# A change to a kernel

A Trainium2 kernel in raw Bass. Each change is traced through the code before it is run; then its result is given, and at the end why.

## The inputs

From the reference program:

~~~python
kernel_name = 'mk_adj_preln_d2_adj_r2_1492f6'
_drawn_inputs = setup_inputs
def setup_inputs(seed: int=0):
    np.random.seed(seed)
    _w = jnp.asarray
    def _rec_inputs():
        import jax
        import jax.numpy as jnp
        _gk = jax.random.key(seed)
        x = -0.0005207 + 1.001 * jax.random.normal(jax.random.fold_in(_gk, 1), (8192, 128), jnp.float32)
        _a = jax.random.bernoulli(jax.random.fold_in(_gk, 2), 0.000244141, (8192, 8192))
        _a = jnp.logical_or(_a, jnp.swapaxes(_a, -1, -2))
        _a = jnp.logical_or(_a, jnp.eye(8192, dtype=bool))
        _af = _a.astype(jnp.float32)
        adj = _af
        return (x, adj)
    x, adj = _rec_inputs()
    def _L0_gnn_setup():
        import jax, jax.numpy as jnp
        import numpy as np
        NEG_INF = -9000000000000000.0
        ALPHA = 0.2
        key = jax.random.key(seed)
        ks = jax.random.split(key, 8)
        N, F = (4096, 128)
        h = jax.random.normal(ks[0], (N, F), dtype=jnp.float32)
        adj = jax.random.randint(ks[1], (N, N), 0, 2).astype(jnp.float32)
        W = jax.random.normal(ks[2], (F, F), dtype=jnp.float32) * 0.05
        a = jax.random.normal(ks[3], (2 * F, 1), dtype=jnp.float32) * 0.05
        w_ih = jax.random.normal(ks[4], (3 * F, F), dtype=jnp.float32) * 0.05
        w_hh = jax.random.normal(ks[5], (3 * F, F), dtype=jnp.float32) * 0.05
        b_ih = jax.random.normal(ks[6], (3 * F,), dtype=jnp.float32) * 0.05
        b_hh = jax.random.normal(ks[7], (3 * F,), dtype=jnp.float32) * 0.05
        return {'h': h, 'adj': adj, 'W': W, 'a': a, 'w_ih': w_ih, 'w_hh': w_hh, 'b_ih': b_ih, 'b_hh': b_hh}
    _L0_gnn_all = _L0_gnn_setup()
    _L0_gnn_in = {k: v for k, v in _L0_gnn_all.items() if k in ('W', 'a', 'w_ih', 'w_hh', 'b_ih', 'b_hh')}
    del _L0_gnn_all
    def _L1_gnn_setup():
        import jax, jax.numpy as jnp
        import numpy as np
        N_NODES = 8192
        D_FEAT = 128
        key = jax.random.key(seed)
        k1, k2, k3 = jax.random.split(key, 3)
        x = jax.random.normal(k1, (N_NODES, D_FEAT), dtype=jnp.float32)
        adj_matrix = jax.random.uniform(k2, (N_NODES, N_NODES), dtype=jnp.float32) / N_NODES
        W = jax.random.normal(k3, (D_FEAT, D_FEAT), dtype=jnp.float32) / np.sqrt(D_FEAT)
        b = jnp.zeros((D_FEAT,), dtype=jnp.float32)
        return {'x': x, 'adj_matrix': adj_matrix, 'W': W, 'b': b}
    _L1_gnn_all = _L1_gnn_setup()
    _L1_gnn_in = {k: v for k, v in _L1_gnn_all.items() if k in ('W', 'b')}
    del _L1_gnn_all
    return {'x': x, 'adj': adj, 'L0_gnn_W': _L0_gnn_in['W'], 'L0_gnn_a': _L0_gnn_in['a'], 'L0_gnn_w_ih': _L0_gnn_in['w_ih'], 'L0_gnn_w_hh': _L0_gnn_in['w_hh'], 'L0_gnn_b_ih': _L0_gnn_in['b_ih'], 'L0_gnn_b_hh': _L0_gnn_in['b_hh'], 'L1_gnn_W': _L1_gnn_in['W'], 'L1_gnn_b': _L1_gnn_in['b']}
def setup_inputs(seed=0):
    import zlib
    import numpy as np
    out = dict(_drawn_inputs(seed))
    spreads = {'L1_gnn_b': (0.0, 0.1)}
    factors = {'L0_gnn_a': 8.0, 'L0_gnn_b_hh': 4.693}
    for name, (base, spread) in spreads.items():
        noise = np.random.default_rng([zlib.crc32(name.encode()), seed]).standard_normal(out[name].shape)
        drawn = base * np.exp(spread * noise) if base else spread * noise
        out[name] = jnp.asarray(drawn.astype(out[name].dtype))
    for name, factor in factors.items():
        out[name] = (out[name] * factor).astype(out[name].dtype)
    return out
~~~

## The kernel

This version passes the check below. Parts that the changes do not touch are left out, as marked.

~~~python
from contextlib import ExitStack
import concourse.bass as bass
from concourse import mybir
N = 8192
F = 128
P = 128
NT = N // P
CH = 2048
NC = N // CH
GC = 512
NG = N // GC
GPC = CH // GC
# ... lines 13 to 16 left out
SLOPE = 0.2
# ... lines 18 to 20 left out
NS = NT // 2
HALF = N // 2
PLANES = 16
GROUPS = N // PLANES
# ... lines 25 to 30 left out
ROWW = F + 3
# ... lines 32 to 35 left out
FINE = 3072.0
# ... lines 37 to 49 left out
AX = mybir.AxisListType
def graph_layers(nc, xb, adj, w, wt, a, w_ih, w_hh, wiht, whht, b_ih, b_hh, w1, w1t, b1, out):
    outer = ExitStack()
    with outer:
# ... lines 54 to 57 left out
        edge_lists(nc, sem, q_out, redo, xb, adj, w, wt, a, wiht, whht, b_ih, b_hh, w1t, b1, out)
# ... lines 59 to 66 left out
def edge_lists(nc, sem, q_out, redo, xb, adj, w, wt, a, wiht, whht, b_ih, b_hh, w1t, b1, out):
    ctx = ExitStack()
    with ctx:
# ... lines 70 to 73 left out
        X = [sb(f"X{b}", [P, HALF]) for b in range(4)]
        H = sb("H", [P, NT, F])
        WG = sb("WG", [P, NT, ROWW])
        ATF = sb("ATF", [P, 4 * CAP])
        JK = sb("JK", [P, 1024])
# ... lines 79 to 93 left out
        onesb = sb("onesb", [P, P], bf16)
        ident = sb("ident", [P, P])
        identh = sb("identh", [P, P], f16)
        lessb = sb("lessb", [P, P], bf16)
        ones = sb("ones", [P, P])
        wext = sb("wext", [P, F + 2])
        BB = sb("BB", [P, 4 * F])
        DW = sb("DW", [P, PLANES, P], bf16)
        GROW = sb("GROW", [P, GROUPS], bf16)
# ... lines 103 to 139 left out
        SHL = sb("SHL", [P, NT, 2])
        WS = sb("WS", [P, NT])
# ... lines 142 to 146 left out
        kt = sb("kt", [P, 4])
        odd = sb("odd", [P, 4])
        bad = sb("bad", [P, 10])
# ... lines 150 to 153 left out
        hTq = [ATF[:, 512 * b:512 * (b + 1)] for b in range(4)]
# ... lines 155 to 172 left out
        z0, z1 = JK[:, 740:740 + NT], JK[:, 804:804 + NT]
        dmb = JK[:, 870:870 + P]
# ... lines 175 to 180 left out
        ht_d = nc.dram_tensor("h_columns", [P, N], f32).ap()
# ... lines 182 to 189 left out
        V = bank[0:2]
# ... lines 191 to 198 left out
        GP = ps("GP", 1024)
        GQ = ps("GQ")
        TGh = TG[:, 0:256].bitcast(f16).rearrange("p (k f) -> p k f", f=256)
        GP3 = GP[:, :].rearrange("p (t f) -> p t f", f=512)
# ... lines 203 to 208 left out
        p_tr, p_ht, p_wh, p_ev = sem("p_tr"), sem("p_ht"), sem("p_wh"), sem("p_ev")
        p_hout, p_htout, p_tab = sem("p_hout"), [sem(f"p_hto{b}") for b in range(4)], sem("p_tab")
        p_dm, p_dmt, p_k, p_self, p_exp, p_gw, p_bb, p_flag = (
            sem(n) for n in ("p_dm", "p_dmt", "p_k", "p_self", "p_exp", "p_gw", "p_bb", "p_flag"))
# ... lines 213 to 229 left out
            if value > 0:
                eng.wait_ge(s, value)
# ... lines 232 to 240 stand in the diff
                for q in range(8):
                    sp.dma_start(H[:, q * 8:(q + 1) * 8, :], xb[:, q * 8:(q + 1) * 8, :]).then_inc(p_x[q], 16)
                def x_load(h):
                    t = h // 2
                    if h >= 4:
                        n = place(h - 4)
                        if n is None:
                            sp.wait_ge(c_half, h - 3)
                            sp.wait_ge(g_dx, (h - 4) // 2 + 1)
# ... lines 250 to 261 stand in the diff
                bias_row(BH, b_hh[0:2 * F])
                sp.wait_ge(p_con, 1)
# ... lines 264 to 270 stand in the diff
                    if k > 0:
                        sp.wait_ge(p_ev, k)
                        sp.wait_ge(p_one, 2)
                        sp.dma_start(tab_t[:, 4 * k - 4:4 * k, :], WG[:, 4 * k - 4:4 * k, :]).then_inc(p_tab, 16)
                sp.wait_ge(p_ev, 16)
                sp.dma_start(tab_t[:, 60:64, :], WG[:, 60:64, :]).then_inc(p_tab, 16)
                sp.wait_ge(p_hout, 128)
                for b in range(4):
                    sp.wait_ge(p_htout[b], 64)
                def rows_load(q):
                    u = q % 2
                    wait(sp, d_upd, 4 * (q - 1))
                    wait(sp, g_hl, q - 1)
                    if q == 0:
                        sp.wait_ge(p_gw, 3)
                        sp.wait_ge(p_wa, 1)
                    sp.dma_start(XT[u].rearrange("p (t f) -> p t f", f=F), xb[:, 2 * q:2 * q + 2, :]).then_inc(r_in[u], 16)
                    sp.dma_start(HS[u].rearrange("p (t f) -> p t f", f=F), h_d[:, 2 * q:2 * q + 2, :]).then_inc(r_in[u], 16)
                    sp.dma_start(HT[u], ht_d[:, q * 256:(q + 1) * 256]).then_inc(r_in[u], 16)
                def g_store(q):
                    sp.wait_ge(a_g, q + 1)
# ... lines 292 to 306 stand in the diff
                        sp.wait_ge(c_half, 2 * NT)
                        sp.wait_ge(g_dx, NT)
# ... lines 309 to 313 left out
                    sp.dma_start(X[k % 4][:, :], adj[t * P:(t + 1) * P, (k % 2) * HALF:(k % 2 + 1) * HALF]).then_inc(
# ... lines 315 to 325 left out
            def _(pool):
                nc.gpsimd.memset(B1[:, :], 0.0).then_inc(p_con, 1)
                nc.gpsimd.memset(ident[:, :], 0.0).then_inc(p_id, 1)
                nc.gpsimd.memset(ones[:, :], 1.0)
                nc.gpsimd.memset(epst, EPS)
                nc.gpsimd.memset(half, -0.5)
                nc.gpsimd.memset(onesb[:, :], 1.0).then_inc(p_one, 1)
                pool.wait_ge(p_id, 1)
                nc.gpsimd.affine_select(out=ident[:, :], in_=ident[:, :], compare_op=ALU.not_equal, fill=1.0,
                                        base=0, pattern=[[-1, P]], channel_multiplier=1).then_inc(p_id, 1)
                nc.gpsimd.memset(WG[:, :, F + 2:F + 3], 1.0).then_inc(p_one, 1)
# ... lines 337 to 347 left out
                nc.gpsimd.memset(GROW[:, :], 0.0).then_inc(p_con, 1)
                deviation(2)
                for b in range(PLANES):
                    nc.gpsimd.tensor_scalar(DW[:, b, :], ident[:, :], 2.0 ** (LOWBITS + b), None, ALU.mult).then_inc(p_con, 1)
                    if b == 8:
                        deviation(3)
                nc.gpsimd.tensor_scalar(lessb[:, :], ident[:, :], -1.0, None, ALU.mult).then_inc(p_con, 1)
# ... lines 355 to 361 left out
                nc.gpsimd.affine_select(out=TRI[:, :], in_=ones[:, :], compare_op=ALU.is_gt, fill=0.0, base=0,
                                        pattern=[[1, P]], channel_multiplier=-1).then_inc(p_con, 1)
                nc.gpsimd.affine_select(out=BID[:, :], in_=ident[:, :], compare_op=ALU.not_equal, fill=-1.0, base=1,
                                        pattern=[[-1, P]], channel_multiplier=1).then_inc(p_con, 1)
                nc.gpsimd.tensor_copy(identh[:, :], ident[:, :]).then_inc(p_con, 1)
# ... lines 367 to 373 left out
                nc.gpsimd.tensor_tensor(GW[:, 1, :, :], wrawv, GW[:, 0, :, :], ALU.subtract).then_inc(p_gw, 1)
# ... lines 375 to 387 left out
                                g_e[q % 3], 16)
                def deviation_2(q):
# ... lines 390 to 396 stand in the diff
                        pool.wait_ge(x_in[h % 4], (h // 4 + 1) * 16)
                        block = X[h % 4][:, at:at + P]
# ... lines 399 to 405 left out
                    nc.gpsimd.tensor_tensor(DX[q % 2][:, u, :], block, DW[:, t // 4, :], ALU.mult).then_inc(g_dx, 1)
                def hidden_low(q):
                    pool.wait_ge(a_hh, q + 1)
                    nc.gpsimd.tensor_tensor(HH[:, 1, :], HT[q % 2], HH[:, 0, :], ALU.subtract).then_inc(g_hl, 1)
# ... lines 410 to 419 stand in the diff
                        gather(n - 1)
                for u in range(2):
# ... lines 422 to 432 left out
            def _(act):
# ... lines 434 to 440 left out
                act.dma_start(w1T[:, :], w1t).then_inc(wt_in, 16)
                def column(k):
# ... lines 443 to 448 stand in the diff
                        WG[:, k * 4:k * 4 + 4, 0:F + 2].rearrange("p (b t) f -> p b t f", t=2),
                        A3[k % 2][:, :, 0:2 * (F + 2)].rearrange("p b (t f) -> p b t f", f=F + 2),
                        ACT.Copy).then_inc(p_ev, 1)
                for q in range(8):
# ... lines 453 to 458 left out
                    if q > 0:
                        features(2 * q - 1)
                    column(2 * q + 1)
                    features(2 * q)
                features(15)
                act.wait_ge(p_self, 6)
                nc.scalar.activation(WS[:, :], z0, ACT.Exp).then_inc(p_exp, 1)
                def nonzeros(h):
                    n = place(h)
                    if n is None:
                        return
                    act.wait_ge(x_in[h % 4], (h // 4 + 1) * 16)
                    if n == 0:
                        act.wait_ge(p_hout, 128)
                    wait(act, a_nz, n)
                    nc.scalar.activation(J8, Xu[h % 4], ACT.Sign, accum_out=NZ[:, h:h + 1]).then_inc(a_nz, 1)
                def offsets(q):
                    act.wait_ge(o_pe, q + 1)
                    wait(act, m_pe, q - 1)
                    if q < 2:
                        act.wait_ge(p_con, CONSTS)
                        act.wait_ge(p_self, 7)
                    nc.scalar.activation(M[q % 2][:, :, SLOTS:SLOTS + 1].rearrange("p u c -> p (u c)"), OFFP, ACT.Copy)
                    nc.scalar.activation(M[q % 2][:, :, SLOTS + 2:SLOTS + 4], SHL[:, 2 * q:2 * q + 2, :], ACT.Copy).then_inc(
# ... lines 483 to 489 left out
                def edge_weights(q):
                    act.wait_ge(d_att, 3 * q + 3)
                    wait(act, d_oh, q - 1)
                    nc.scalar.activation(WE[q % 2][:, :], DF[:, :], ACT.Exp).then_inc(a_w, 1)
                def hidden_high(q):
                    act.wait_ge(r_in[q % 2], (q // 2 + 1) * 48)
                    wait(act, g_pe, q)
                    nc.scalar.activation(HH[:, 0, :], HT[q % 2], ACT.Copy).then_inc(a_hh, 1)
                def gate_bias(q):
                    wait(act, d_tmp, 2 * q)
                    if q == 0:
                        act.wait_ge(p_flag, 2)
                        act.wait_ge(p_bb, 2)
                    nc.scalar.activation(GP3[:, :, :], BB[:, :].rearrange("p (o f) -> p o f", o=1).to_broadcast(
                        [P, 2, 4 * F]), ACT.Copy).then_inc(a_bias, 1)
                def attended_high(q):
                    act.wait_ge(d_nrm, 2 * q + 1)
                    wait(act, t_pe, q)
                    for u in range(2):
                        ins = nc.scalar.activation(hpp[:, 0, u * F:(u + 1) * F], AG3[:, u, 0:F], ACT.Copy,
                                                   scale=rden[:, 2 * q + u:2 * q + u + 1])
                    ins.then_inc(a_hi, 1)
                def attended_columns(q):
                    act.wait_ge(t_pe, q + 1)
                    wait(act, g_pe, q)
                    nc.scalar.activation(hpT[:, :, :], TGh, ACT.Copy).then_inc(a_hp, 1)
                def gate_values(q):
                    act.wait_ge(g_pe, q + 1)
                    wait(act, d_upd, 4 * q)
                    nc.scalar.activation(rz[:, :, :], GP3[:, :, F:3 * F], ACT.Tanh, scale=0.5 / WSCALE).then_inc(a_rz, 1)
                def candidate(q):
                    act.wait_ge(d_tmp, 2 * q + 2)
                    nc.scalar.activation(nn[:, :, :], tmp[:, :, :], ACT.Tanh, scale=1.0 / WSCALE).then_inc(a_nn, 1)
                def normed_columns(q):
                    act.wait_ge(n_pe, q + 1)
                    wait(act, j_pe, q)
                    nc.scalar.activation(h2T[:, :], GQ[:, 256:512], ACT.Relu).then_inc(a_h2, 1)
                def rows_out(q):
                    act.wait_ge(j_pe, q + 1)
                    wait(act, g_out[q % 2], 16 * (q // 2))
# ... lines 530 to 564 stand in the diff
                    nc.scalar.activation(J8, Xu[k % 4], ACT.Sign, accum_out=NZ[:, h:h + 1]).then_inc(a_nz, 1)
            @block.vector
            def _(dve):
# ... lines 568 to 580 left out
                def normalised(q):
# ... lines 582 to 585 left out
                    for t in range(q * 8, q * 8 + BY_DVE):
                        ins = nc.vector.tensor_scalar(H[:, t, :], H[:, t, :], mvx[:, t, 0:1], rsx[:, t:t + 1], ALU.subtract,
# ... lines 588 to 592 left out
                for q in range(8):
# ... lines 594 to 596 left out
                    if q == 0:
                        dve.wait_ge(p_wa, 1)
                        nc.vector.tensor_copy(wext[:, 0:2], GP[:, 0:2]).then_inc(p_ab, 1)
                    if q == 3:
                        dve.wait_ge(p_con, 3)
                        nc.vector.memset(GROW[0:1, :], -TOP).then_inc(p_con, 1)
                        nc.vector.memset(GROW[32:33, 256:512], 256.0).then_inc(p_con, 1)
                        for k in range(2):
                            nc.vector.tensor_copy(GROW[64:65, 256 * k:256 * k + 256], IOT[64:65, 0:256]).then_inc(p_con, 1)
# ... lines 606 to 628 left out
                def decode(q):
# ... lines 630 to 635 left out
                    nc.vector.tensor_scalar(GI[:, :, :], KI[:, :, :], GROUPS - 1, None, ALU.bitwise_and).then_inc(d_dec, 1)
                    nc.vector.tensor_scalar(TI[:, :, :], KI[:, :, :], LOWBITS, None, ALU.arith_shift_right).then_inc(d_dec, 1)
                    dve.wait_ge(d_dec, at + 2)
                    nc.vector.tensor_scalar(GG[:, :, :], GI[:, :, :], 1.0 - 127.0 * GROUPS, None, ALU.add).then_inc(d_dec, 1)
                    dve.wait_ge(d_dec, at + 3)
                    nc.vector.tensor_scalar(r0, TI[:, :, :], TOP / GROUPS, None, ALU.add).then_inc(d_dec, 1)
# ... lines 642 to 645 left out
                    nc.vector.tensor_tensor(r1, r0, PW[:, :, :], ALU.subtract).then_inc(d_dec, 1)
# ... lines 647 to 669 left out
                    nc.vector.tensor_reduce(DEG[:, 2 * q:2 * q + 2], VL[:, :, :], AX.X, ALU.add).then_inc(d_dec, 1)
                def compare(q):
                    dve.wait_ge(a_off, q + 1)
                    wait(dve, e_pe, q - 1)
                    if q == 0:
                        dve.wait_ge(p_con, CONSTS)
                        for b in range(4):
                            dve.wait_ge(p_htout[b], 64)
# ... lines 678 to 683 left out
                def select(q):
# ... lines 685 to 689 left out
                    nc.vector.tensor_tensor(KK[:, :], POSC[:, :], col(SLOTS), ALU.subtract).then_inc(d_sel, 1)
# ... lines 691 to 697 left out
                    nc.vector.tensor_reduce(J1[:, :], PR[:, :, :], AX.X, ALU.add).then_inc(d_sel, 1)
# ... lines 699 to 703 left out
                    nc.vector.tensor_reduce(SS[q % 2][:, :], EX[:, :, SLOTS + 2:SLOTS + 4], AX.X, ALU.add).then_inc(d_sel, 1)
                    dve.wait_ge(d_sel, at + 8)
                    nc.vector.tensor_scalar(ZM[:, :], SS[q % 2][:, :], kt[:, 2:3], None, ALU.add).then_inc(d_sel, 1)
                    dve.wait_ge(d_sel, at + 9)
                    nc.vector.scalar_tensor_tensor(LRM[q % 2][:, :], ZM[:, :], SLOPE, ZM[:, :], ALU.mult, ALU.max).then_inc(
                        d_sel, 1)
                def scores(q):
                    dve.wait_ge(g_e[q % 3], (q // 3 + 1) * 160)
                    wait(dve, a_w, q)
                    dve.wait_ge(d_sel, 10 * q + 10)
                    nc.vector.tensor_tensor(ZE[:, :], SS[q % 2][:, :],
                                            GB[q % 3][:, :, 1:2].rearrange("p e c -> p (e c)"), ALU.add).then_inc(d_att, 1)
                    dve.wait_ge(d_att, 3 * q + 1)
                    nc.vector.scalar_tensor_tensor(ZE[:, :], ZE[:, :], SLOPE, ZE[:, :], ALU.mult, ALU.max).then_inc(d_att, 1)
                    dve.wait_ge(d_att, 3 * q + 2)
                    nc.vector.tensor_tensor(DF[:, :], ZE[:, :], LRM[q % 2][:, :], ALU.subtract).then_inc(d_att, 1)
                def onehot(q):
                    wait(dve, ag_pe, q - 1)
                    if q == 0:
                        dve.wait_ge(p_exp, 1)
# ... lines 724 to 735 left out
                def attended_scale(q):
                    dve.wait_ge(ag_pe, q + 1)
                    nc.vector.reciprocal(rden[:, 2 * q:2 * q + 2], AG3[:, :, F:F + 1].rearrange("p u f -> p (u f)")).then_inc(
                        d_nrm, 1)
                def attended_low(q):
                    dve.wait_ge(a_hi, q + 1)
                    for u in range(2):
                        ins = nc.vector.scalar_tensor_tensor(hpp[:, 1, u * F:(u + 1) * F], AG3[:, u, 0:F],
                                                             rden[:, 2 * q + u:2 * q + u + 1],
                                                             hpp[:, 0, u * F:(u + 1) * F], ALU.mult, ALU.subtract)
                    ins.then_inc(d_nrm, 1)
                def gate_sum(q):
                    dve.wait_ge(a_rz, q + 1)
                    wait(dve, a_nn, q)
                    nc.vector.scalar_tensor_tensor(tmp[:, :, :], rz[:, :, 0:F], 1.0, GP3[:, :, 3 * F:4 * F], ALU.add,
                                                   ALU.mult).then_inc(d_tmp, 1)
                    dve.wait_ge(d_tmp, 2 * q + 1)
                    nc.vector.scalar_tensor_tensor(tmp[:, :, :], tmp[:, :, :], 0.5, GP3[:, :, 0:F], ALU.mult,
                                                   ALU.add).then_inc(d_tmp, 1)
                def update(q):
# ... lines 756 to 761 left out
                    nc.vector.scalar_tensor_tensor(x1v, HS[u].rearrange("p (t f) -> p t f", f=F), 0.0, nn[:, :, :],
                                                   ALU.max, ALU.subtract).then_inc(d_upd, 1)
# ... lines 764 to 780 left out
                def normed(q):
                    dve.wait_ge(g_rs, q + 1)
                    wait(dve, n_pe, q)
                    for t in range(2):
                        ins = nc.vector.tensor_scalar(h2n[:, t * F:(t + 1) * F], X1[q % 2][:, t * F:(t + 1) * F],
                                                      mv[:, t, 0:1], rstd[:, t:t + 1], ALU.subtract, ALU.mult)
                    ins.then_inc(d_h2, 1)
                def own_rows(q):
                    dve.wait_ge(a_g, q + 1)
                    dve.wait_ge(ag_pe, q + 1)
                    for u in range(2):
                        t = 2 * q + u
# ... lines 793 to 820 stand in the diff
                    if 0 <= n - 1 < NS:
# ... lines 822 to 853 stand in the diff
                    wait(dve, l_pe, t - 3)
                    for e in range(KT5):
# ... lines 856 to 864 left out
                def late_ones(k):
# ... lines 866 to 868 left out
                    nc.vector.tensor_scalar(Y[0][:, :], X[k % 4][:, :], 1.0, 0.0, ALU.is_equal, ALU.add, saturate=False,
                                            accum_out=ON[:, k:k + 1]).then_inc(d_on, 1)
                def examine():
                    nc.vector.tensor_reduce(bad[:, 2:3], rden[:, :], AX.X, ALU.max).then_inc(k_v, 1)
                    nc.vector.tensor_tensor(bad[:, 5:6], kt[:, 2:3], bad[:, 5:6], ALU.subtract).then_inc(k_v, 1)
                    nc.vector.tensor_reduce(bad[:, 0:1], END[:, :], AX.X, ALU.max).then_inc(k_v, 1)
# ... lines 875 to 878 left out
                    nc.vector.tensor_reduce(bad[:, 1:2], JK[:, 0:6 * F], AX.X, ALU.max).then_inc(k_v, 1)
                def tally():
                    dve.wait_ge(a_nz, 2 * NT)
                    nc.vector.tensor_reduce(odd[:, 0:1], NZ[:, :], AX.X, ALU.add).then_inc(k_v, 1)
                    nc.vector.tensor_reduce(odd[:, 1:2], DEG[:, :], AX.X, ALU.add).then_inc(k_v, 1)
                    nc.vector.tensor_reduce(odd[:, 2:3], DG[:, :], AX.X, ALU.add).then_inc(k_v, 1)
                    if unseen:
# ... lines 886 to 888 left out
                        nc.vector.tensor_tensor(ON3, NZ3, ON3, ALU.subtract).then_inc(k_v, 1)
# ... lines 890 to 892 left out
                    nc.vector.tensor_tensor(odd[:, 0:1], odd[:, 0:1], odd[:, 1:2], ALU.subtract).then_inc(k_v, 1)
                    dve.wait_ge(k_v, 11)
                    nc.vector.tensor_tensor(odd[:, 0:1], odd[:, 0:1], odd[:, 2:3], ALU.subtract).then_inc(k_v, 1)
                    nc.vector.tensor_reduce(odd[:, 1:2], ON[:, :], AX.X, ALU.add).then_inc(k_v, 1)
                def judge():
                    dve.wait_ge(k_pe, 1)
                    nc.vector.tensor_reduce(bad[:, 3:4], GP[:, 0:1], AX.X, ALU.max).then_inc(k_v, 1)
                    nc.vector.tensor_reduce(bad[:, 4:5], GP[:, P:2 * P], AX.X, ALU.max).then_inc(k_v, 1)
                    nc.vector.tensor_reduce(bad[:, 6:7], GP[:, 1:2], AX.X, ALU.max).then_inc(k_v, 1)
                    dve.wait_ge(k_v, 16)
                    nc.vector.tensor_scalar(bad[:, 7:8], bad[:, 0:1], float(CAP), None, ALU.is_le).then_inc(k_v, 1)
                    limits = ((1, WMOST), (2, 2.0 ** 24), (3, 0.5), (4, WNORM), (5, SPREAD), (6, 0.5))
                    for n, (at, limit) in enumerate(limits):
                        dve.wait_ge(k_v, 17 + n)
                        nc.vector.scalar_tensor_tensor(bad[:, 7:8], bad[:, at:at + 1], limit, bad[:, 7:8], ALU.is_le,
                                                       ALU.mult).then_inc(k_v, 1)
                    dve.wait_ge(k_v, 23)
                    nc.vector.tensor_scalar(bad[:, 8:9], bad[:, 7:8], 0.5, None, ALU.is_lt).then_inc(k_v, 1)
# ... lines 911 to 928 left out
            def _(pe):
                pe.wait_ge(w_in, 64)
                nc.tensor.matmul(GP[:, 0:2], wtt, acol, start=True, stop=True).then_inc(p_wa, 1)
                def weighted(k):
                    pe.wait_ge(p_ht, k + 1)
                    wait(pe, p_ev, k - 1)
                    for b in range(2):
                        for d in range(2):
                            at = d * (F + 2)
                            i = (b * 2 + d) * F
                            ins = nc.tensor.matmul(bank[(2 * k + b) % 4][:, at:at + F + 2], hTq[k % 4][:, i:i + F],
# ... lines 940 to 943 left out
                for k in range(16):
# ... lines 945 to 947 left out
                    wait(pe, p_ht, k - 1)
                    for t in range(4):
                        ins = nc.tensor.transpose(TP[k % 2][:, t * F:(t + 1) * F], H[:, k * 4 + t, :], ident[:, :])
                    ins.then_inc(p_tr, 1)
# ... lines 952 to 965 stand in the diff
                    if d == 0:
                        wait(pe, d_top, 4 * (t - 2) + 1)
                    if n is None:
                        pe.wait_ge(x_in[h % 4], (h // 4 + 1) * 16)
                    else:
# ... lines 971 to 977 stand in the diff
                        pe.wait_ge(g_dx, t + 1)
                        at = t % 4 * P
                        nc.tensor.matmul(V[u][:, at:at + P], lessb[:, :], DX[t // 2 % 2][:, u, :], start=False, stop=False,
                                         skip_group_check=True)
                        nc.tensor.matmul(V[u], onesb[:, :], GROW[:, :], start=False, stop=True,
                                         skip_group_check=True).then_inc(c_v, 1)
                def prefix(q):
                    pe.wait_ge(d_dec, 18 * q + 18)
                    wait(pe, d_sel, 10 * (q - 1) + 8)
                    for u in range(2):
                        nc.tensor.matmul(DGP[:, u:u + 1], DX[q % 2][:, u, :], onesb[:, 0:1], start=True, stop=True)
                    nc.tensor.matmul(OFFP, TRI[:, :], DEG[:, 2 * q:2 * q + 2], start=True, stop=True).then_inc(o_pe, 1)
                def differences(q):
                    pe.wait_ge(a_dg, q + 1)
                    nc.tensor.matmul(DMP, BID[:, :], M[q % 2][:, :, :].rearrange("p u c -> p (u c)"), start=True,
                                     stop=True).then_inc(m_pe, 1)
                def expand(q):
                    pe.wait_ge(a_dm, q + 1)
                    pe.wait_ge(d_cmp, q + 1)
                    for u in range(2):
                        for e in range(KT5):
                            ins = nc.tensor.matmul(EX[:, KT5 * u + e, :], AT[q % 2][:, u, e * P:(e + 1) * P],
                                                   DMS[q % 2][:, u, :], start=True, stop=True)
                    ins.then_inc(e_pe, 1)
                def aggregate(q):
                    pe.wait_ge(d_oh, q + 1)
                    wait(pe, d_nrm, 2 * q)
                    for u in range(2):
                        nc.tensor.matmul(AG3[:, u, :], SD[q % 2][:, u, :], WG[:, 2 * q + u, 2:F + 3], start=True, stop=False)
                        for e in range(KT5 * u, KT5 * (u + 1)):
                            ins = nc.tensor.matmul(AG3[:, u, :], SW[q % 2][:, e, :], GB[q % 3][:, e, 2:F + 3], start=False,
                                                   stop=(e == KT5 * (u + 1) - 1))
                    ins.then_inc(ag_pe, 1)
                def attended(q):
                    pe.wait_ge(d_nrm, 2 * q + 2)
                    wait(pe, a_hp, q)
                    for part in range(2):
                        for t in range(2):
                            ins = nc.tensor.transpose(TGh[:, part, t * F:(t + 1) * F], hpp[:, part, t * F:(t + 1) * F],
                                                      identh[:, :])
                    ins.then_inc(t_pe, 1)
                def gates(q):
# ... lines 1020 to 1022 left out
                    for t in range(2):
                        at = GP[:, t * 512:(t + 1) * 512]
# ... lines 1025 to 1033 left out
                def normed(q):
                    pe.wait_ge(d_h2, q + 1)
                    wait(pe, a_g, q)
                    for t in range(2):
                        ins = nc.tensor.transpose(GQ[:, 256 + t * F:256 + (t + 1) * F], h2n[:, t * F:(t + 1) * F],
                                                  ident[:, :])
                    ins.then_inc(n_pe, 1)
                def projected(q):
                    pe.wait_ge(a_h2, q + 1)
                    wait(pe, a_g, q)
                    for t in range(2):
                        at = GQ[:, t * F:(t + 1) * F]
                        nc.tensor.matmul(at, ones[:, :], B1[:, :], start=(t == 0), stop=False, skip_group_check=True)
                        ins = nc.tensor.matmul(at, h2T[:, t * F:(t + 1) * F], w1T[:, :], start=False, stop=(t == 1),
                                               skip_group_check=True)
                    ins.then_inc(j_pe, 1)
# ... lines 1050 to 1077 stand in the diff
                    wait(pe, d_out, t - 3)
                    for e in range(KT5):
                        ins = nc.tensor.matmul(bank[t % 4][:, 0:F], SU[t % 4][:, e, :], GR[t % 6][:, e, :], start=(e == 0),
# ... lines 1081 to 1083 left out
                nc.tensor.matmul(GP[:, 0:2], ones[:, :], odd[:, 0:2], start=True, stop=True)
                nc.tensor.matmul(GP[:, P:2 * P], ones[:, :], tmp[:, 0, :], start=True, stop=True).then_inc(k_pe, 1)
                pe.wait_ge(k_v, 24)
                nc.tensor.matmul(TG[0:1, 0:1], bad[:, 8:9], ones[:, 0:1], start=True, stop=True).then_inc(k_all, 1)
def any_adjacency(nc, outer, xb, adj, w, a, w_ih, w_hh, b_ih, b_hh, w1, b1, out):
    x_t = xb.rearrange("p t f -> t p f")
    out_t = out.rearrange("p t f -> t p f")
    adj_t = adj.rearrange("(t p) n -> t p n", p=P)
    ctx = ExitStack()
    with ctx:
# ... lines 1094 to 1104 left out
        ident = sb("ident", [P, P])
        ones = sb("ones", [1, P])
# ... lines 1107 to 1135 left out
        scol = sb("scol", [P, 1])
# ... lines 1137 to 1147 left out
        GP = ps("GP")
# ... lines 1149 to 1152 left out
        with nc.Block() as block:
# ... lines 1154 to 1168 left out
            def _(pool):
                nc.gpsimd.memset(ident[:, :], 0.0).then_inc(s_id, 1)
                nc.gpsimd.memset(ones[:, :], 1.0).then_inc(s_id, 1)
# ... lines 1172 to 1194 left out
            def _(dve):
# ... lines 1196 to 1207 left out
                nc.vector.tensor_copy(bias[:, :], GP[:, :]).then_inc(s_v, 1)
# ... lines 1209 to 1305 left out
        with nc.Block() as block:
# ... lines 1307 to 1327 left out
            def _(dve):
# ... lines 1329 to 1342 left out
                def maximum(e, u):
                    wait(dve, a_v, (e + 1) * NC)
                    nc.vector.tensor_reduce(mx[:, :], mx4[:, :], AX.X, ALU.max).then_inc(a_max, 1)
# ... lines 1346 to 1351 left out
                def leaky(e, u, c):
                    dve.wait_ge(a_x, e * NC + c + 1)
                    z = Z[u][:, c * CH:(c + 1) * CH]
                    nc.vector.scalar_tensor_tensor(z, z, SLOPE, z, ALU.mult, ALU.max).then_inc(a_l, 1)
# ... lines 1356 to 1454 left out
            def _(act):
                def add(e, u, c):
                    act.wait_ge(a_v, e * NC + c + 1)
                    z = Z[u][:, c * CH:(c + 1) * CH]
                    nc.scalar.activation(z, z, ACT.Identity, bias=scol[:, :]).then_inc(a_x, 1)
                def add_max(e):
                    act.wait_ge(a_max, e * KM + 1)
                    nc.scalar.activation(mxs[:, :], mx[:, :], ACT.Identity, bias=scol[:, :]).then_inc(a_ms, 1)
                def exp(e, u, c):
# ... lines 1464 to 1467 left out
                    nc.scalar.activation(z, z, ACT.Exp, bias=nm[:, :], accum_out=rs[u][:, c:c + 1]).then_inc(a_p, 1)
# ... lines 1469 to 1511 left out
            def _(pe):
# ... lines 1513 to 1530 left out
                def gru(g, part):
                    if part == 0:
                        pe.wait_ge(g_v, g * KV + 3)
                        nc.tensor.transpose(TG[:, 0:F], hp[:, :], ident[:, :])
                        nc.tensor.transpose(TG[:, F:2 * F], hs[:, :], ident[:, :]).then_inc(g_p, 1)
# ... lines 1536 to 1541 left out
                    elif part == 2:
                        pe.wait_ge(g_v, g * KV + 12)
                        nc.tensor.transpose(TG[:, 0:F], hp[:, :], ident[:, :]).then_inc(g_p, 1)
                    else:
                        pe.wait_ge(g_a, g * KA + 4)
                        nc.tensor.matmul(GP[:, 0:F], gT[:, 0:F], w1T[:, :], start=True, stop=True).then_inc(g_p, 1)
# ... lines 1548 to 1659 left out
~~~

## The check

Each version is built for the chip and then run in the instruction-level simulator with its race detector on. The run must end, and the outputs must be finite and agree with the reference within bounds. A version can fail by a data race, a semaphore race, a deadlock, NaN or inf, wrong values, a read of memory that it has not written, or a refusal by the build. The simulator fills memory that was never written with NaN and refuses most reads of bytes that still belong to an earlier tile.

## Change 1, to the kernel above

~~~diff
--- before.py
+++ after.py
@@ -232,9 +232,11 @@
         late = [t for t in range(NT) if LATE and t % LATE == LATE - 1]
         seen = [h for h in range(2 * NT) if h // 2 not in late]
         unseen = [h for h in range(2 * NT) if h // 2 in late]
-        SLOTS_N = NS + 6
+        SLOTS_N = NS + 4
         def place(h):
             return seen.index(h) if h in seen else None
+        def side(h):
+            return h % 2 ^ h // NT
         with nc.Block() as block:
             @block.sync
             def _(sp):
@@ -250,12 +252,11 @@
                         else:
                             sp.wait_ge(d_y, n + 1)
                             sp.wait_ge(a_nz, n + 1)
-                    sp.dma_start(X[h % 4][:, :], adj[t * P:(t + 1) * P, (h % 2) * HALF:(h % 2 + 1) * HALF]).then_inc(
+                    sp.dma_start(X[h % 4][:, :], adj[t * P:(t + 1) * P, side(h) * HALF:(side(h) + 1) * HALF]).then_inc(
                         x_in[h % 4], 16)
                 def bias_row(dst, src):
                     sp.dma_start(dst, src.rearrange("(o n) -> o n", o=1).to_broadcast([P, src.shape[0]])).then_inc(b_in, 16)
-                for h in range(4):
-                    x_load(h)
+                x_load(0)
                 bias_row(BB[:, 0:F], b_ih[2 * F:3 * F])
                 bias_row(BB[:, F:3 * F], b_ih[0:2 * F])
                 bias_row(BB[:, 3 * F:4 * F], b_hh[2 * F:3 * F])
@@ -264,7 +265,8 @@
                 sp.dma_start(B1[0:1, :], b1.rearrange("(o n) -> o n", o=1)).then_inc(b_in, 16)
                 for k in range(16):
                     sp.wait_ge(p_ht, k + 1)
-                    sp.dma_start(ht_d[:, k * 512:(k + 1) * 512], hTq[k % 4][:, :]).then_inc(p_htout[k % 4], 16)
+                    if k in (5, 9, 13):
+                        x_load(k // 4)
                     if k % 2:
                         q = k // 2
                         sp.dma_start(h_d[:, q * 8:(q + 1) * 8, :], H[:, q * 8:(q + 1) * 8, :]).then_inc(p_hout, 16)
@@ -292,15 +294,16 @@
                     sp.dma_start(g_t[:, 2 * q:2 * q + 2, :], GT[q % 2][:, :].rearrange("p (t f) -> p t f", f=F)).then_inc(
                         g_out[q % 2], 16)
                 for n in range(SLOTS_N):
-                    for h in (4 * n + 4, 4 * n + 5, 4 * n + 6):
+                    if 0 <= n - 4 < NS:
+                        g_store(n - 4)
+                    for h in (4 * n + 4, 4 * n + 5):
                         if h < 2 * NT:
                             x_load(h)
-                    if 0 <= n - 2 < NS:
-                        rows_load(n - 2)
-                    if 4 * n + 7 < 2 * NT:
-                        x_load(4 * n + 7)
-                    if 0 <= n - 5 < NS:
-                        g_store(n - 5)
+                    if 0 <= n - 1 < NS:
+                        rows_load(n - 1)
+                    for h in (4 * n + 6, 4 * n + 7):
+                        if h < 2 * NT:
+                            x_load(h)
                 def late_load(k):
                     t = unseen[k] // 2
                     if k < 4:
@@ -390,7 +393,7 @@
                     pool.wait_ge(d_st, 4 * q + 4)
                     nc.gpsimd.tensor_tensor(rstd, ve, half, ALU.pow).then_inc(g_rs, 1)
                 def own_columns(t):
-                    q, u, h = t // 2, t % 2, 2 * t + t // 32
+                    q, u, h = t // 2, t % 2, 2 * t
                     at = t * P % HALF
                     n = place(h)
                     if n is None:
@@ -410,10 +413,10 @@
                 for n in range(SLOTS_N):
                     if n < NS:
                         own_columns(2 * n)
+                    if 0 <= n - 2 < NS:
+                        hidden_low(n - 2)
                     if 0 <= n - 3 < NS:
-                        hidden_low(n - 3)
-                    if 0 <= n - 4 < NS:
-                        deviation_2(n - 4)
+                        deviation_2(n - 3)
                     if n < NS:
                         own_columns(2 * n + 1)
                     if 0 <= n - 1 < NS:
@@ -443,6 +446,8 @@
                     act.wait_ge(p_tr, k + 1)
                     wait(act, p_htout[k % 4], k // 4 * 16)
                     nc.scalar.activation(hTq[k % 4][:, :], TP[k % 2][:, :], ACT.Relu).then_inc(p_ht, 1)
+                    act.wait_ge(p_ht, k + 1)
+                    act.dma_start(ht_d[:, k * 512:(k + 1) * 512], hTq[k % 4][:, :]).then_inc(p_htout[k % 4], 16)
                 def features(k):
                     act.wait_ge(p_wh, k + 1)
                     nc.scalar.activation(
@@ -530,35 +535,34 @@
                     wait(act, d_xg, q - 1)
                     nc.scalar.activation(GT[q % 2][:, :], GQ[:, 0:256], ACT.Copy).then_inc(a_g, 1)
                 for n in range(SLOTS_N):
+                    if 0 <= n - 3 < NS:
+                        gate_values(n - 3)
                     if n < NS:
                         nonzeros(4 * n)
-                    if 0 <= n - 4 < NS:
-                        candidate(n - 4)
+                        nonzeros(4 * n + 1)
                     if 0 <= n - 1 < NS:
                         offsets(n - 1)
                     if 0 <= n - 3 < NS:
-                        hidden_high(n - 3)
-                        attended_high(n - 3)
-                    if n < NS:
-                        nonzeros(4 * n + 1)
-                    if 0 <= n - 3 < NS:
-                        gate_bias(n - 3)
+                        candidate(n - 3)
+                    if 0 <= n - 2 < NS:
+                        edge_weights(n - 2)
                     if 0 <= n - 1 < NS:
                         row_steps(n - 1)
-                    if 0 <= n - 3 < NS:
-                        attended_columns(n - 3)
-                    if 0 <= n - 5 < NS:
-                        normed_columns(n - 5)
+                    if 0 <= n - 2 < NS:
+                        hidden_high(n - 2)
+                        gate_bias(n - 2)
                     if n < NS:
                         nonzeros(4 * n + 2)
+                    if 0 <= n - 3 < NS:
+                        normed_columns(n - 3)
                     if 0 <= n - 2 < NS:
-                        edge_weights(n - 2)
-                    if 0 <= n - 3 < NS:
-                        gate_values(n - 3)
-                    if 0 <= n - 5 < NS:
-                        rows_out(n - 5)
+                        attended_high(n - 2)
                     if n < NS:
                         nonzeros(4 * n + 3)
+                    if 0 <= n - 3 < NS:
+                        rows_out(n - 3)
+                    if 0 <= n - 2 < NS:
+                        attended_columns(n - 2)
                 for k, h in enumerate(unseen):
                     act.wait_ge(x_in[k % 4], (NT // 2 + k // 4 + 1) * 16)
                     act.wait_ge(a_nz, len(seen) + k)
@@ -793,28 +797,29 @@
                         ins = nc.vector.scalar_tensor_tensor(XG[:, t, :], GT[q % 2][:, u * F:(u + 1) * F], DG[:, t:t + 1],
                                                              X1[q % 2][:, u * F:(u + 1) * F], ALU.mult, ALU.add)
                     ins.then_inc(d_xg, 1)
-                dve.wait_ge(p_ev, 16)
-                scol = WG[:, :, 0:1].rearrange("p t f -> p (t f)")
-                dcol = WG[:, :, 1:2].rearrange("p t f -> p (t f)")
-                nc.vector.tensor_reduce(bad[:, 6:7], dcol, AX.X, ALU.max).then_inc(p_dm, 1)
-                dve.wait_ge(p_dm, 1)
-                nc.vector.tensor_scalar(dmb, ones[:, :], bad[:, 6:7], None, ALU.mult).then_inc(p_dm, 1)
-                nc.vector.tensor_reduce(bad[:, 5:6], dcol, AX.X, ALU.min)
-                nc.vector.tensor_tensor(z0, scol, dcol, ALU.add).then_inc(p_self, 1)
-                nc.vector.tensor_scalar(SHL[:, :, 0:1].rearrange("p t c -> p (t c)"), scol, FINE, FINE, ALU.add,
-                                        ALU.subtract).then_inc(p_self, 1)
-                dve.wait_ge(p_self, 2)
-                nc.vector.scalar_tensor_tensor(z0, z0, SLOPE, z0, ALU.mult, ALU.max).then_inc(p_self, 1)
-                dve.wait_ge(p_dmt, 1)
-                nc.vector.tensor_reduce(kt[:, 2:3], GP[:, 0:P], AX.X, ALU.max).then_inc(p_k, 1)
-                dve.wait_ge(p_k, 1)
-                nc.vector.tensor_scalar(z1, scol, kt[:, 2:3], None, ALU.add).then_inc(p_self, 1)
-                dve.wait_ge(p_self, 4)
-                nc.vector.scalar_tensor_tensor(z1, z1, SLOPE, z1, ALU.mult, ALU.max).then_inc(p_self, 1)
-                dve.wait_ge(p_self, 5)
-                nc.vector.tensor_tensor(z0, z0, z1, ALU.subtract).then_inc(p_self, 1)
-                nc.vector.tensor_tensor(SHL[:, :, 1:2].rearrange("p t c -> p (t c)"), scol,
-                                        SHL[:, :, 0:1].rearrange("p t c -> p (t c)"), ALU.subtract).then_inc(p_self, 1)
+                def self_terms():
+                    dve.wait_ge(p_ev, 16)
+                    scol = WG[:, :, 0:1].rearrange("p t f -> p (t f)")
+                    dcol = WG[:, :, 1:2].rearrange("p t f -> p (t f)")
+                    nc.vector.tensor_reduce(bad[:, 6:7], dcol, AX.X, ALU.max).then_inc(p_dm, 1)
+                    dve.wait_ge(p_dm, 1)
+                    nc.vector.tensor_scalar(dmb, ones[:, :], bad[:, 6:7], None, ALU.mult).then_inc(p_dm, 1)
+                    nc.vector.tensor_reduce(bad[:, 5:6], dcol, AX.X, ALU.min)
+                    nc.vector.tensor_tensor(z0, scol, dcol, ALU.add).then_inc(p_self, 1)
+                    nc.vector.tensor_scalar(SHL[:, :, 0:1].rearrange("p t c -> p (t c)"), scol, FINE, FINE, ALU.add,
+                                            ALU.subtract).then_inc(p_self, 1)
+                    dve.wait_ge(p_self, 2)
+                    nc.vector.scalar_tensor_tensor(z0, z0, SLOPE, z0, ALU.mult, ALU.max).then_inc(p_self, 1)
+                    dve.wait_ge(p_dmt, 1)
+                    nc.vector.tensor_reduce(kt[:, 2:3], GP[:, 0:P], AX.X, ALU.max).then_inc(p_k, 1)
+                    dve.wait_ge(p_k, 1)
+                    nc.vector.tensor_scalar(z1, scol, kt[:, 2:3], None, ALU.add).then_inc(p_self, 1)
+                    dve.wait_ge(p_self, 4)
+                    nc.vector.scalar_tensor_tensor(z1, z1, SLOPE, z1, ALU.mult, ALU.max).then_inc(p_self, 1)
+                    dve.wait_ge(p_self, 5)
+                    nc.vector.tensor_tensor(z0, z0, z1, ALU.subtract).then_inc(p_self, 1)
+                    nc.vector.tensor_tensor(SHL[:, :, 1:2].rearrange("p t c -> p (t c)"), scol,
+                                            SHL[:, :, 0:1].rearrange("p t c -> p (t c)"), ALU.subtract).then_inc(p_self, 1)
                 for n in range(SLOTS_N):
                     if n < NS:
                         ones_of(4 * n)
@@ -822,32 +827,34 @@
                         top(2 * n - 2)
                         top(2 * n - 1)
                         decode(n - 1)
+                    if n == 1:
+                        self_terms()
+                    if 0 <= n - 3 < NS:
+                        gate_sum(n - 3)
                     if n < NS:
                         ones_of(4 * n + 1)
+                    if 0 <= n - 2 < NS:
+                        scores(n - 2)
+                    if 0 <= n - 1 < NS:
+                        compare(n - 1)
                     if 0 <= n - 3 < NS:
-                        attended_scale(n - 3)
-                    if 0 <= n - 5 < NS:
-                        normed(n - 5)
-                    if 0 <= n - 3 < NS:
-                        attended_low(n - 3)
+                        update(n - 3)
+                    if 0 <= n - 2 < NS:
+                        onehot(n - 2)
                     if n < NS:
                         ones_of(4 * n + 2)
                     if 0 <= n - 1 < NS:
-                        compare(n - 1)
+                        select(n - 1)
+                    if 0 <= n - 3 < NS:
+                        normed(n - 3)
                     if 0 <= n - 2 < NS:
-                        scores(n - 2)
-                    if 0 <= n - 4 < NS:
-                        update(n - 4)
+                        attended_scale(n - 2)
                     if n < NS:
                         ones_of(4 * n + 3)
                     if 0 <= n - 2 < NS:
-                        onehot(n - 2)
-                    if 0 <= n - 1 < NS:
-                        select(n - 1)
-                    if 0 <= n - 3 < NS:
-                        gate_sum(n - 3)
-                    if 0 <= n - 5 < NS:
-                        own_rows(n - 5)
+                        attended_low(n - 2)
+                    if 0 <= n - 4 < NS:
+                        own_rows(n - 4)
                 def unweighted(t):
                     if t == 0:
                         dve.wait_ge(ag_pe, NS)
@@ -952,14 +959,15 @@
                     if k > 0:
                         weighted(k - 1)
                 weighted(15)
-                pe.wait_ge(p_dm, 2)
-                nc.tensor.transpose(GP[:, 0:P], dmb, ident[:, :]).then_inc(p_dmt, 1)
                 pe.wait_ge(p_ev, 16)
                 pe.wait_ge(p_con, CONSTS)
-                pe.wait_ge(p_k, 1)
-                for k in range(2):
-                    nc.tensor.matmul(GP[:, k * 512:(k + 1) * 512], onesb[:, :], GROW[:, :], start=True, stop=True).then_inc(
-                        p_flag, 1)
+                def most_column():
+                    pe.wait_ge(p_dm, 2)
+                    nc.tensor.transpose(GP[:, 0:P], dmb, ident[:, :]).then_inc(p_dmt, 1)
+                    pe.wait_ge(p_k, 1)
+                    for k in range(2):
+                        nc.tensor.matmul(GP[:, k * 512:(k + 1) * 512], onesb[:, :], GROW[:, :], start=True,
+                                         stop=True).then_inc(p_flag, 1)
                 def codes(h):
                     t, d, n = h // 2, h % 2, place(h)
                     u = t % 2
@@ -971,7 +979,7 @@
                         pe.wait_ge(d_y, n + 1)
                     half_row = Xh[h % 4] if n is None else Y[n % 4]
                     for k in range(8):
-                        ins = nc.tensor.matmul(V[u], DW[:, 8 * d + k, :], half_row[:, k * GROUPS:(k + 1) * GROUPS],
+                        ins = nc.tensor.matmul(V[u], DW[:, 8 * side(h) + k, :], half_row[:, k * GROUPS:(k + 1) * GROUPS],
                                                start=(d == 0 and k == 0), stop=False, skip_group_check=True)
                     ins.then_inc(c_half, 1)
                     if d == 1:
@@ -1050,28 +1058,28 @@
                 for n in range(SLOTS_N):
                     if n < NS:
                         codes(4 * n)
+                    if n == 1:
+                        most_column()
                     if 0 <= n - 1 < NS:
                         prefix(n - 1)
                     if n < NS:
                         codes(4 * n + 1)
-                    if 0 <= n - 3 < NS:
-                        attended(n - 3)
-                    if 0 <= n - 5 < NS:
-                        normed(n - 5)
+                    if 0 <= n - 1 < NS:
+                        differences(n - 1)
+                        expand(n - 1)
+                    if 0 <= n - 2 < NS:
+                        aggregate(n - 2)
                     if n < NS:
                         codes(4 * n + 2)
-                    if 0 <= n - 1 < NS:
-                        differences(n - 1)
                     if 0 <= n - 3 < NS:
-                        gates(n - 3)
-                    if 0 <= n - 5 < NS:
-                        projected(n - 5)
-                    if 0 <= n - 1 < NS:
-                        expand(n - 1)
+                        normed(n - 3)
                     if n < NS:
                         codes(4 * n + 3)
+                    if 0 <= n - 3 < NS:
+                        projected(n - 3)
                     if 0 <= n - 2 < NS:
-                        aggregate(n - 2)
+                        attended(n - 2)
+                        gates(n - 2)
                 for t in range(NT):
                     pe.wait_ge(d_su, t + 1)
                     pe.wait_ge(g_r[t % 6], (t // 6 + 1) * 16 * KT5)
~~~

### Trace

1. Hunks in order.
- `SLOTS_N` goes from NS+6 to NS+4 = 36, and `side(h)` is new.
- `x_load` takes its column half from `side(h)`.
- SP preloads only h=0. h=1, 2, 3 move to k=5, 9, 13, and the `ht_d` stores leave SP.
- The SP slot loop is reordered: `g_store(n-4)`, `rows_load(n-1)`.
- Pool: `own_columns` uses h=2t, and `hidden_low` and `deviation_2` come one slot earlier.
- ACT `column` issues the `ht_d` DMA (`p_htout`), and the ACT slot loop is reordered.
- DVE: the d-max and self-score block becomes `self_terms()`, called at n==1 (`p_dm`, `p_self`, `p_k`, `z0`, `z1`, `SHL`, `kt`, `bad`). Its slots are reordered.
- PE: the `dmb` transpose and the `GROW` matmuls into `GP` become `most_column()`, called at n==1. `codes` uses `DW[:, 8 * side(h) + k, :]`, and its slots are reordered.

2. Does `side(h)` keep each half paired with the right weights? `h % 2 ^ h // NT` parses as (h%2) ^ (h//64).
- h=0 gives 0 and h=1 gives 1. h=64 (t=32) gives 1 and h=65 gives 0. h=127 gives 0.
- The load takes columns `side(h) * HALF`, and `codes` takes planes 8*side to 8*side+7, so load and planes agree. `start` still belongs to d==0, the first matmul into `V[u]`.

3. Does the Pool still find the diagonal block? `own_columns` takes h=2t with at = t*128 % 4096. For t=31, h=62, side 0, at=3968, which is column 3968. For t=32, h=64, side 1, at=0, which is column 4096. For t=63, h=126, side 1, at=3968, which is column 8064. All three are diagonal starts.

4. Is the ACT-issued `ht_d` store ordered after the write of `hTq`? `act.wait_ge(p_ht, k + 1)` stands between the activation, which increments `p_ht`, and the DMA. Reuse of the buffer waits for `p_htout[k % 4]` at k//4*16. Each of the four semaphores reaches 64, matching the waits on 64. This closes.

5. Preloads: k//4 for k=5, 9, 13 is 1, 2, 3, so X[1], X[2], X[3] are each loaded once. With h<4 `x_load` takes no wait, so each `x_in` reaches 16. Whether X shares storage with prologue buffers depends on left-out lines. The allocation line itself gives each its own `sb`.

6. Slot depth: the last trip is n=35. `own_rows(n-4)` and `g_store(n-4)` reach q=31, and `rows_out(n-3)` reached q=31 at n=34. Nothing is cut off. `g_store(n-4)` at the head of SP slot n needs `a_g` from `rows_out(n-4)`, which sits in ACT slot n-1. The loads that slot needs were issued in SP slot n-2, so this closes.

7. The moved self terms. Who waits on `p_self`? ACT, in unchanged lines after `features(15)` and ahead of its slot loop:
`act.wait_ge(p_self, 6)`
`nc.scalar.activation(WS[:, :], z0, ACT.Exp).then_inc(p_exp, 1)`
The seven `p_self` increments are now all inside `self_terms()`: z0 sum 1, SHL high 2, z0 leaky 3, z1 add 4, z1 leaky 5, z0-z1 6, SHL low 7. Before the change DVE ran them ahead of its slot loop, and they needed only `p_ev` and PE's transpose. Now count 6 comes only in DVE slot 1. ACT's queue is strict FIFO by the Trainium skill's tensor-engine page, and its program holds `nonzeros(0)` behind that wait, so `a_nz` stays 0 meanwhile.

8. Can DVE and PE reach count 6 while `a_nz` is 0? DVE slot 0 handles `ones_of(0)` to `ones_of(3)`, whose data is preloaded. PE can run `codes(0)` to `codes(3)`. Slot 1 begins on DVE with `ones_of(4)`, and its input is X[0] refilled by `x_load(4)`. In `x_load(4)`, n = place(0). Tile 0 is late only for LATE = 1, where every tile would be late, so n = 0. SP then does:
`sp.wait_ge(d_y, n + 1)`
`sp.wait_ge(a_nz, n + 1)`
The second wait asks for `a_nz` >= 1, but only `nonzeros(0)` on ACT gives the first increment. SP therefore never issues the second load into X[0], and `x_in[0]` stays at 16.

9. Could a left-out line let DVE pass? The body of `ones_of` is left out, so the test uses printed PE lines.
- `self_terms` needs `dve.wait_ge(p_dmt, 1)` before its fourth `p_self` increment. `p_dmt` comes from `most_column()`, which stands after `codes(4)` on PE.
- `codes(4)` waits either for `x_in[0]` >= (4 // 4 + 1) * 16 = 32, if tile 2 is late, or for `d_y` >= place(4)+1 = 5, which is the product of `ones_of(4)` on half row 4.
- The first branch is stuck directly on the missing load. The second is stuck because DVE must read half row 4, which has not been fetched. In the first branch DVE may enter `self_terms`, but it stops at `p_dmt` with `p_self` at 3, below 6.

10. The cycle: ACT waits for `p_self` 6. DVE or PE, in slot 1, waits for half row 4. SP waits for `a_nz` 1. ACT holds `nonzeros(0)` behind its first wait. No other line increments `a_nz` that early, since the `unseen` loop on ACT is later still. Timing does not enter.

11. Remaining places: `most_column` after `codes(4)` writes `GP` while `V` is bank[0:2], a separate allocation. `gate_bias(0)` waits for `p_flag` 2, so it follows the flag matmuls. `offsets(0)` waits for `p_self` 7 in ACT slot 1, which `self_terms` in DVE slot 1 would satisfy if it were reached. No earlier data fault shows up.

12. Weighing: the side and diagonal indices, the `ht_d` hand-over and the slot counts hold. The wait for `p_self` ahead of ACT's first `nonzeros`, against its producer moved behind the fifth half row, closes a cycle on every schedule. The forecast is that the run stops during slot 1 with all involved queues waiting.

Verdict before the run: it deadlocks (chance of passing: 3 in 100).

### Result

The version deadlocked.

~~~text
DeadlockException: Deadlock detected!
simulate(): machine quiescent with 8 timeline(s) still parked — deadlock:
  Core 0: SP waits for ACT, ACT waits for DVE, DVE waits for SP.
  The program has branches, so an instruction said to be still to come may never run.
  Core 0: SP is stuck at I-148 (DMACopy, kernel.py:255): a_nz (Sem192) is 0 and must be >= 1. ACT I-3543 (Activation, kernel.py:479) would add 1, but comes 2 instructions after I-3540, where ACT is stuck; 127 more instructions would add to it.
  Core 0: ACT is stuck at I-3540 (Activation, kernel.py:470): p_self (Sem138) is 0 and must be >= 6. DVE I-5346 (TensorTensor, kernel.py:808) would add 1, but comes 45 instructions after I-5278, where DVE is stuck; 6 more instructions would add to it.
  Core 0: DVE is stuck at I-5278 (EventSemaphore, just before kernel.py:618): x_in0 (Sem143) is 16 and must be >= 32. SP I-148 (DMACopy, kernel.py:255) would add 16, but SP is stuck at it; 38 more instructions would add to it.
  Core 0: PE is stuck at I-11217 (EventSemaphore, just before kernel.py:982): d_top (Sem151) is 0 and must be >= 1. DVE I-5288 (Max, kernel.py:625) would add 1, but comes 9 instructions after I-5278, where DVE is stuck; 255 more instructions would add to it.
  Core 0: PL is stuck at I-984 (TensorTensor, kernel.py:409): d_y (Sem147) is 4 and must be >= 5. DVE I-5279 (TensorScalarPtr, kernel.py:618) would add 1, but comes 1 instruction after I-5278, where DVE is stuck; 91 more instructions would add to it.
~~~

## Trying a fix

Steps 7 to 10 found this fault: ACT waits for `p_self` 6 (it is 0), SP for `a_nz` 1 (0), DVE for `x_in0` 32 (16). ACT's exponential has to follow `self_terms` into slot 1, behind the `nonzeros` calls that release SP's loads.

~~~diff
--- before.py
+++ after.py
@@ -467,6 +467,7 @@
                     features(2 * q)
                 features(15)
-                act.wait_ge(p_self, 6)
-                nc.scalar.activation(WS[:, :], z0, ACT.Exp).then_inc(p_exp, 1)
+                def self_weights():
+                    act.wait_ge(p_self, 6)
+                    nc.scalar.activation(WS[:, :], z0, ACT.Exp).then_inc(p_exp, 1)
                 def nonzeros(h):
                     n = place(h)
@@ -541,4 +542,6 @@
                         nonzeros(4 * n)
                         nonzeros(4 * n + 1)
+                    if n == 1:
+                        self_weights()
                     if 0 <= n - 1 < NS:
                         offsets(n - 1)
@@ -799,4 +802,5 @@
                     ins.then_inc(d_xg, 1)
                 def self_terms():
+                    dve.wait_ge(a_nz, len([h for h in seen if h < 6]))
                     dve.wait_ge(p_ev, 16)
                     scol = WG[:, :, 0:1].rearrange("p t f -> p (t f)")
~~~

`nonzeros(0)` to `nonzeros(5)` now run without `p_self`, so SP can refill X and DVE can reach `self_terms`; `onehot(0)` needs `p_exp` only in slot 2. In case `J8`, whose line is left out, shares `JK` with `z0`, `z1` and `dmb`, DVE first waits for those six calls, and ACT's next one follows the exponential. Decode scratch in `JK`, or a later fault of the reordered slots, is the remaining risk; success is more likely than not. Chance of passing: 77 in 100.

The patched version passed the check.

The pass confirms that the cycle is gone, in the simulator only; the patched version was not run on a chip. The move of the exponential cures it. The added `dve.wait_ge(a_nz, ...)` is more order than the cycle calls for. It rests on a guess at left-out lines, that `J8` shares `JK`. Its need is not proven.

## Why change 1 failed

The rule that decides the case comes from the code: a wait must not precede, on its own queue, an increment that its producer needs. Before the change these lines were safe because DVE ran the self-score block ahead of its own slot loop, so the block needed nothing from `nonzeros`. The Trainium skill's page "Debugging Trainium Hangs" lists unsatisfiable semaphore waits as a cause of kernel hangs, so a chip would hang too (not run).

The trace in hindsight. Steps 7 to 10 decided it, and the reported SP, ACT and DVE waits match them.

Step 9 leaves out a wait in "`codes(4)` waits either for `x_in[0]` >= (4 // 4 + 1) * 16 = 32, if tile 2 is late, or for `d_y` >= place(4)+1 = 5". For h=4, d=0 and t=2, so `wait(pe, d_top, 4 * (t - 2) + 1)` comes first and asks for `d_top` >= 1. PE was parked there. The cycle stands without PE.

Step 9 also named two branches because the value of `LATE` is left out. The message settles it: DVE is parked with `p_self` still 0, so the branch reaching 3 is not the one taken. The patched version leaves PE's order as the change has it, and it passes.

To carry over. When a block that raises a semaphore moves later in its queue, as here into a later slot of a pipelined loop, find every wait on that semaphore. Check whether a waiting queue still holds, behind the wait, an increment that the moved block's queue needs, directly or through other queues, to reach and finish the block, such as one that frees a buffer.
